# A change to a kernel

A Trainium2 kernel in raw Bass. Each change is traced through the code before it is run; then its result is given, and at the end why.

## The kernel

This version passes the check below. Parts that the changes do not touch are left out, as marked.

~~~python
from contextlib import ExitStack
import numpy as np
# ... lines 3 to 8 stand in the diff
ACT = mybir.ActivationFunctionType
AX = mybir.AxisListType
P = 128
NSEQ, S, D = 64, 64, 256
H, HD = 16, 16
MLP = 1024
BS = 8
NB = NSEQ // BS
BT = BS * S
NT = BT // P
KT = D // P
MC = MLP // P
PAIRS = P // (2 * HD)
PP = H // 4
VW = 4 * HD + 2
# ... lines 24 to 28 left out
COLS = {}
# ... lines 30 to 37 left out
    def __init__(self, attn, mlp, nxt, before_attn=None, before_mlp=None, late=False):
        self.attn, self.mlp, self.nxt = attn, mlp, nxt
        self.before_attn, self.before_mlp, self.late = before_attn, before_mlp, late
# ... lines 41 to 43 left out
    nxt = (2 * i + 1, 1, i) if last else (2 * i + 1, 0, i + 1)
# ... lines 45 to 47 left out
    step(Step((1, 0, 1), (0, 0, 0), (2, 1, 0), (0, 0), None, late=True))
# ... lines 49 to 56 left out
def wait(eng, sem, value):
    if isinstance(value, int) and value <= 0:
        return
    eng.wait_ge(sem, value)
def build(nc, a, out):
    with ExitStack() as ctx:
        def sb(name, shape, dt=F32):
            return ctx.enter_context(nc.sbuf_tensor(name, shape, dt))
        def sem(name):
            return ctx.enter_context(nc.semaphore(name))
        def sems(name):
            return [sem(f"{name}_l0"), sem(f"{name}_l1")]
        ident = sb("ident", [P, P])
        identb = sb("identb", [P, P], BF16)
# ... lines 71 to 79 stand in the diff
        carrier = sb("carrier", [P, 1])
        bk_par = sb("bk_par", [P, 2])
        half_neg = sb("half_neg", [P, NT])
        condT = sb("condT", [P, KT, NSEQ])
        siluT = sb("siluT", [P, KT, NSEQ])
        col1 = sb("col1", [P, 8])
# ... lines 86 to 97 stand in the diff
        rstd_a = sb("rstd_a", [P, NT])
        qexp = sb("qexp", [P, KT, BS, PAIRS, S])
        kpar = sb("kpar", [P, KT, 2, BT])
        vals = sb("vals", [P, BS, PP, VW])
        probs = sb("probs", [P, 4, H // 2 * S])
        probsT = sb("probsT", [P, 2, H // 2 * S])
# ... lines 104 to 106 left out
        attnT = sb("attnT", [P, KT, BT])
        gated_a = sb("gated_a", [P, 2, D])
# ... lines 109 to 117 stand in the diff
        rstd_m = sb("rstd_m", [P, NT])
        hid = sb("hid", [P, MC, BT])
# ... lines 120 to 127 stand in the diff
        bank_l = [ctx.enter_context(nc.psum_tensor(f"bank_l{i}", [P, 512], F32)) for i in range(2)]
        q_bank, k_bank = (bank_t[0], bank_s[0]), (bank_t[1], bank_s[1])
        v_at = (bank_o[1][:, 0:D], bank_o[1][:, D:2 * D], bank_t[0][:, 0:D], bank_t[1][:, 0:D])
        gate_dram = nc.dram_tensor("gate_table", [2, NSEQ, D], F32, kind="Internal").ap()
        const_loaded, cond_loaded, cols_loaded = sem("const_loaded"), sem("cond_loaded"), sem("cols_loaded")
        rows_loaded, wada_loaded, wad1_loaded = sem("rows_loaded"), sem("wada_loaded"), sem("wad1_loaded")
        wqkv_loaded, wproj_loaded, w1_loaded, w2_loaded = sems("wqkv_loaded"), sems("wproj_loaded"), sems("w1_loaded"), sems("w2_loaded")
        zeroed, setup_dve, setup_exp = sem("zeroed"), sem("setup_dve"), sem("setup_exp")
        bk_ready, pool_const = sem("bk_ready"), sem("pool_const")
        silu_ready, mods_done, gates_done, fold_done = sem("silu_ready"), sem("mods_done"), sem("gates_done"), sem("fold_done")
        tables_ready, gates_ready = sem("tables_ready"), sem("gates_ready")
        x_loaded, gate_a_loaded, gate_m_loaded = sem("x_loaded"), sem("gate_a_loaded"), sem("gate_m_loaded")
        pad_loaded, pad_ready = sem("pad_loaded"), sem("pad_ready")
        stored = sem("stored")
# ... lines 142 to 147 stand in the diff
        scores_done, max_done, shifted, probs_ready = sem("scores_done"), sem("max_done"), sem("shifted"), sem("probs_ready")
        probsT_done, probsT_ready, pv_done, recip_done = sem("probsT_done"), sem("probsT_ready"), sem("pv_done"), sem("recip_done")
# ... lines 150 to 155 stand in the diff
        stats_done_m, aggr_done_m, var_done_m, rstd_done_m, xn_done_m = sem("stats_done_m"), sem("aggr_done_m"), sem("var_done_m"), sem("rstd_done_m"), sem("xn_done_m")
        xnT_done_m, mod_mul_m, mod_add_m = sem("xnT_done_m"), sem("mod_mul_m"), sem("mod_add_m")
        up_done, gelu_done, down_done = sem("up_done"), sem("gelu_done"), sem("down_done")
        res_m_ready, mlp_out = sems("res_m_ready"), sems("mlp_out")
        down_gated = sem("down_gated")
        down_read = [down_gated, mlp_out[1]]
        x_v = a["x"].rearrange("(b t p) d -> b p t d", t=NT, p=P)
        out_v = out.rearrange("(b t p) d -> b p t d", t=NT, p=P)
        gate_v = gate_dram.rearrange("g (b t s) d -> g b s t d", t=NT, s=2)
        def col(name, k=0):
            at = COLS[name][0] + k
            return cols[:, at:at + 1]
        def row(name):
            return rows[:, ROWS.index(name), :]
        block = ctx.enter_context(nc.Block())
# ... lines 171 to 227 stand in the diff
        def _(pe):
            seen = set()
            def first_use(sem_, value=16):
# ... lines 231 to 274 stand in the diff
                        wait(pe, pad_ready, b + 1)
                    wait(pe, q_act, 4 * n + 4)
                    wait(pe, q_dve, 4 * n + 4)
                    wait(pe, k_act, 2 * n + 2)
                    wait(pe, k_dve, 2 * n + 2)
                if s >= 2:
                    wait(pe, shifted, BS * n + s - 1)
                bank = bank_s[s % 2]
                mask = causal[:, :] if l == 0 else pad_bf[:, s * S:(s + 1) * S]
                pe.matmul(bank[:, :].rearrange("p (g k) -> p g k", k=S), identb[:, :], mask.unsqueeze(1).to_broadcast([P, H // 2, S]), start=True, stop=False)
                for j in range(KT):
                    for u in range(2):
                        pp = 2 * j + u
                        mm = pe.matmul(bank[:, pp * P:(pp + 1) * P].rearrange("p (e k) -> p e k", e=2), qexp[:, j, s, 2 * u:2 * u + 2, :].rearrange("p a q -> p (a q)"),
                                       kpar[:, j, :, s * S:(s + 1) * S], start=False, stop=(pp == PP - 1))
                mm.then_inc(scores_done, 1)
# ... lines 291 to 300 left out
            def pv(n, l, s, before):
# ... lines 302 to 305 left out
                if s % 2 == 0:
                    if s >= 2:
                        wait(pe, proj_read[l], NT * before[2] + s // 2)
                    elif before[0] is not None:
                        wait(pe, proj_read[before[0]], NT * (before[1] + 1))
                for pp in range(PP):
                    mm = pe.matmul(bank_o[s % 2][:, pp * VW:(pp + 1) * VW], probsT[:, s % 2, pp * P:(pp + 1) * P], vals[:, s, pp, :], start=True, stop=True)
                mm.then_inc(pv_done, 1)
# ... lines 314 to 316 left out
            def project(n, l, t):
                first_use(wproj_loaded[l])
                wait(pe, attnT_ready, BS * n + 2 * t + 2)
                for k in range(KT):
# ... lines 321 to 335 stand in the diff
                    if t < 2:
                        wait(pe, gelu_done, MC * (m + 1))
                    else:
                        wait(pe, down_read[l], NT * b + t - 1)
                for c in range(first, end):
                    mm = pe.matmul(bank_l[t % 2][:, 0:D], hid[:, c, t * P:(t + 1) * P], w2[l][:, c, :], start=(c == 0), stop=(c == MC - 1))
                if end == MC:
                    mm.then_inc(down_done, 1)
            pe.wait_ge(silu_ready, 1)
            pe.wait_ge(wada_loaded, 16)
            for which, at in enumerate((1, 0, 4, 3)):
                for j in range(KT):
                    for k in range(KT):
                        c0 = at * D + j * P
                        o0 = (which * KT + j) * NSEQ
                        mm = pe.matmul(bank_s[0][:, o0:o0 + NSEQ], wada[:, k, c0:c0 + P], siluT[:, k, :], start=(k == 0), stop=(k == KT - 1))
# ... lines 352 to 368 left out
            def step(st):
# ... lines 370 to 385 left out
                for s in (0, 1):
                    scores(n, l, b, s)
                if isinstance(n, int) and n == 0:
                    first_use(wproj_loaded[1])
                    for k in range(KT):
                        mm = pe.matmul(bank_l[1][:, 0:D], bv_wide[:, k, :], wproj[1][:, k, :], start=(k == 0), stop=(k == KT - 1))
                    mm.then_inc(fold_done, 1)
                if st.mlp:
# ... lines 394 to 405 stand in the diff
                    for s in (2 * g - 2, 2 * g - 1):
                        pv(n, l, s, before)
                    if st.mlp and g == 1:
                        up(m, lm, 6)
                    elif st.mlp and g == 2:
                        down(m, lm, bm, 1, 0, 4)
                    elif st.mlp:
# ... lines 413 to 444 left out
        def _(dve):
            def stats(n, x, arrived, st_, mv, ve, done, aggr, var, read):
                for t in range(NT):
                    arrived(t)
                    dve.bn_stats(st_[:, t, :], x[:, t, :]).then_inc(done, 1)
                wait(dve, done, NT * (n + 1))
                wait(dve, read, NT * n)
                dve.memset(carrier[:, :], 0.0)
                for t in range(NT):
# ... lines 454 to 471 stand in the diff
                    dve.tensor_tensor(tmp, src, factor, ALU.mult).then_inc(mul, 1)
                for k in range(KT):
# ... lines 474 to 495 stand in the diff
                for pr in (2, 3):
                    r = slice(32 * pr, 32 * pr + 32)
                    dst, src = qexp[r, j, :, pr, :], q_bank[j][r, :].rearrange("p (s q) -> p s q", q=S)
                    if l == 0:
                        i = dve.tensor_copy(dst, src)
                    else:
                        i = dve.tensor_scalar(dst, src, cols[r, COLS["bq"][0] + j:COLS["bq"][0] + j + 1], None, ALU.add)
                    i.then_inc(q_dve, 1)
            def keys(n, l):
                wait(dve, qk_done, 4 * n + 4)
# ... lines 506 to 530 left out
            def divide(n, s):
# ... lines 532 to 536 left out
                for b in range(2):
                    r = slice(b * S, (b + 1) * S)
                    src = bank[r, :, b * 2 * HD:(b + 1) * 2 * HD].rearrange("p a (e d) -> p a e d", e=2)
                    dve.tensor_tensor(attn_n[r, s % 2, :, :, :], src, recip[r, s % 2, :, :].unsqueeze(3).to_broadcast([S, PP, 2, HD]), ALU.mult).then_inc(attn_n_ready, 1)
            def add_projection(n, l, b, t):
                wait(dve, proj_done, NT * n + t + 1)
                if l == 0:
                    wait(dve, gate_a_loaded, 32 * (b + 1))
                    dve.tensor_tensor(gated_a[:, t % 2, :], bank_o[0][:, 0:D], gate_a[:, t, :], ALU.mult).then_inc(proj_gated, 1)
                    wait(dve, proj_gated, NT * b + t + 1)
                    src = gated_a[:, t % 2, :]
# ... lines 548 to 555 stand in the diff
                    wait(dve, gate_m_loaded, 32 * (b + 1))
# ... lines 557 to 568 stand in the diff
            dve.tensor_scalar(siluT[:, :, :], siluT[:, :, :], 1.0, None, ALU.add).then_inc(setup_dve, 1)
            dve.wait_ge(setup_dve, 1)
            dve.reciprocal(siluT[:, :, :], siluT[:, :, :]).then_inc(setup_dve, 1)
            dve.wait_ge(setup_dve, 2)
            dve.tensor_tensor(siluT[:, :, :], siluT[:, :, :], condT[:, :, :], ALU.mult).then_inc(silu_ready, 1)
            dve.wait_ge(zeroed, 2)
            for e in range(2):
# ... lines 576 to 582 stand in the diff
                dve.tensor_scalar(col1[:, 2 * i:2 * i + 2], cols[:, at:at + 2], 1.0, None, ALU.add).then_inc(setup_dve, 1)
            dve.wait_ge(setup_dve, 6)
            dve.wait_ge(mods_done, 1)
            n_tab = 6
            for norm, (g, be, sh) in enumerate((("g1", "be1", "bada_sh_a"), ("g2", "be2", "bada_sh_m"))):
                for k in range(KT):
                    sc_ps = bank_s[0][:, (2 * norm * KT + k) * NSEQ:(2 * norm * KT + k + 1) * NSEQ]
                    sh_ps = bank_s[0][:, ((2 * norm + 1) * KT + k) * NSEQ:((2 * norm + 1) * KT + k + 1) * NSEQ]
                    one = col1[:, 2 * norm + k:2 * norm + k + 1]
                    dve.tensor_scalar(mod_mul[:, 0, norm, k, :], sc_ps, one, col(g, k), ALU.add, ALU.mult).then_inc(setup_dve, 1)
                    dve.tensor_scalar(tmp_mod[:, k, norm * NSEQ:(norm + 1) * NSEQ], sc_ps, one, col(be, k), ALU.add, ALU.mult).then_inc(setup_dve, 1)
                    n_tab += 2
                    dve.wait_ge(setup_dve, n_tab)
                    i = dve.scalar_tensor_tensor(out=mod_add[:, 0, norm, k, :], in0=sh_ps, scalar=col(sh, k), in1=tmp_mod[:, k, norm * NSEQ:(norm + 1) * NSEQ],
                                                 op0=ALU.add, op1=ALU.add)
# ... lines 598 to 603 stand in the diff
                dve.tensor_tensor(gates[:, g, :], bank_o[0][0:NSEQ, g * D:(g + 1) * D], rows[0:NSEQ, ROWS.index(name), :], ALU.add).then_inc(gates_ready, 1)
            dve.wait_ge(mods_done, 2)
            for norm, sh in enumerate(("sh1_1", "sh2_1")):
                for k in range(KT):
                    sc_ps = bank_l[0][:, (2 * norm * KT + k) * NSEQ:(2 * norm * KT + k + 1) * NSEQ]
                    sh_ps = bank_l[0][:, ((2 * norm + 1) * KT + k) * NSEQ:((2 * norm + 1) * KT + k + 1) * NSEQ]
                    dve.tensor_scalar(mod_mul[:, 1, norm, k, :], sc_ps, col1[:, 4 + 2 * norm + k:5 + 2 * norm + k], None, ALU.add)
                    i = dve.tensor_scalar(mod_add[:, 1, norm, k, :], sh_ps, col(sh, k), None, ALU.add)
            i.then_inc(tables_ready, 1)
            dve.wait_ge(tables_ready, 2)
            def step(st):
                if st.mlp:
# ... lines 616 to 623 stand in the diff
                n, l, b = st.attn
                queries(n, l, 0)
                if l == 1:
                    pad_mask(n, b)
                if st.mlp:
                    stats_mlp(m, lm, bm)
# ... lines 630 to 640 stand in the diff
                    dve.wait_ge(fold_done, 1)
                    dve.tensor_tensor(row("bproj_1"), bank_l[1][:, 0:D], row("bproj_1"), ALU.add).then_inc(tables_ready, 1)
                for g in range(1, BS // 2):
                    shift(n, 2 * g)
                    shift(n, 2 * g + 1)
# ... lines 646 to 671 stand in the diff
            def queries(n, l, j):
                wait(act, qk_done, 4 * n + 2 * j + 1)
                wait(act, scores_done, BS * n)
                for pr in (0, 1):
                    r = slice(32 * pr, 32 * pr + 32)
                    bias = 0.0 if l == 0 else cols[r, COLS["bq"][0] + j:COLS["bq"][0] + j + 1]
                    act.activation(qexp[r, j, :, pr, :], q_bank[j][r, :].rearrange("p (s q) -> p s q", q=S), ACT.Identity, bias=bias).then_inc(q_act, 1)
            def keys(n, l):
                wait(act, qk_done, 4 * n + 2)
                for e, name in enumerate(("even", "odd")):
                    bias = 0.0 if l == 0 else bk_par[:, e:e + 1]
                    act.activation(kpar[:, 0, e, :], k_bank[0][:, :], ACT.Identity, bias=bias, scale=col(name)).then_inc(k_act, 1)
            def values(n, t):
                wait(act, v_done, NT * n + max(t + 1, 2))
                wait(act, pv_done, BS * n)
                src = v_at[t][0:S, :].rearrange("p (a b e d) -> p a b e d", a=PP, b=2, e=2)
                for e in range(2):
                    dst = vals[e * S:(e + 1) * S, 2 * t, :, 0:4 * HD].rearrange("p a (b e d) -> p a b e d", b=2, e=2)
                    act.activation(dst[:, :, :, e, :], src[:, :, :, e, :], ACT.Copy).then_inc(v_act, 1)
# ... lines 691 to 693 left out
            def read_probsT(n, s):
                wait(act, probsT_done, BS * n + s + 1)
                wait(act, pv_done, BS * n + s - 1)
                act.activation(probsT[:, s % 2, :], bank_t[s % 2][:, :], ACT.Copy).then_inc(probsT_ready, 1)
            def read_attnT(n, s):
                wait(act, attn_nT_done, BS * n + s + 1)
                if s == 0:
                    wait(act, proj_done, NT * n)
# ... lines 702 to 721 stand in the diff
                n, l, b = st.attn
                queries(n, l, 0)
                keys(n, l)
                queries(n, l, 1)
# ... lines 726 to 731 stand in the diff
                exps(n, 1)
                for g in range(1, BS // 2):
                    read_probsT(n, 2 * g - 2)
# ... lines 735 to 740 stand in the diff
                    read_attnT(n, 2 * g - 2)
                    read_attnT(n, 2 * g - 1)
                    if st.mlp and g == 1:
# ... lines 744 to 751 stand in the diff
            def rstd(n, ve, out_, var, xn_done, done):
# ... lines 753 to 781 stand in the diff
                    rstd(m, ve_m, rstd_m, var_done_m, xn_done_m, rstd_done_m)
# ... lines 783 to 793 stand in the diff
def by_pair_parity(w):
    w = np.asarray(w)
# ... lines 796 to 837 left out
~~~

## The check

Each version is built for the chip and then run in the instruction-level simulator with its race detector on. The run must end, and the outputs must be finite and agree with the reference within bounds. A version can fail by a data race, a semaphore race, a deadlock, NaN or inf, wrong values, a read of memory that it has not written, or a refusal by the build. The simulator fills memory that was never written with NaN and refuses most reads of bytes that still belong to an earlier tile.

## Change 1, to the kernel above

~~~diff
--- before.py
+++ after.py
@@ -3,6 +3,7 @@
 import concourse.bass as bass
 from concourse import mybir
 F32 = mybir.dt.float32
+F32R = mybir.dt.float32r
 BF16 = mybir.dt.bfloat16
 U8 = mybir.dt.uint8
 ALU = mybir.AluOpType
@@ -71,9 +72,9 @@
         causal = sb("causal", [P, S], BF16)
         cols = sb("cols", [P, NCOLS])
         rows = sb("rows", [P, len(ROWS), D])
-        wqkv = [sb(f"wqkv{l}", [P, KT, 3 * D]) for l in range(2)]
+        wqkv = [[sb(f"wqkv{l}_{part}", [P, KT, 3 * D], F32R) for part in ("hi", "lo")] for l in range(2)]
         wproj = [sb(f"wproj{l}", [P, KT, D]) for l in range(2)]
-        w1 = [sb(f"w1_{l}", [P, KT, MLP]) for l in range(2)]
+        w1 = [[sb(f"w1_{l}_{part}", [P, KT, MLP], F32R) for part in ("hi", "lo")] for l in range(2)]
         w2 = [sb(f"w2_{l}", [P, MC, D]) for l in range(2)]
         mod_mul = sb("mod_mul", [P, 2, 2, KT, NSEQ])
         mod_add = sb("mod_add", [P, 2, 2, KT, NSEQ])
@@ -86,12 +87,10 @@
         gates = sb("gates", [NSEQ, 2, D])
         x_in = [sb("x_in", [P, NT, D]), sb("x_mid", [P, NT, D])]
         x_attn = [sb(f"x_attn{l}", [P, NT, D]) for l in range(2)]
-        x_out = sb("x_out", [P, NT, D])
-        mlp_dst = [x_in[1], x_out]
+        xn = sb("xn", [P, NT, D])
+        xm = [sb(f"xm_{part}", [P, KT, BT], F32R) for part in ("hi", "lo")]
+        gate_bias = sb("gate_bias", [P, 2, D])
         gate_a = sb("gate_a", [P, NT, D])
-        res_a = sb("res_a", [P, NT, D])
-        xn_a = sb("xn_a", [P, NT, D])
-        xmT_a = sb("xmT_a", [P, KT, BT])
         stats_a_buf = sb("stats_a", [P, NT, 6])
         mv_a = sb("mv_a", [P, NT, 2])
         ve_a = sb("ve_a", [P, NT])
@@ -109,9 +108,6 @@
         pad_u8 = sb("pad_u8", [P, BT], U8)
         pad_bf = sb("pad_bf", [P, BT], BF16)
         gate_m = sb("gate_m", [P, NT, D])
-        res_m = sb("res_m", [P, NT, D])
-        xn_m = sb("xn_m", [P, NT, D])
-        xmT_m = sb("xmT_m", [P, KT, BT])
         stats_m = sb("stats_m", [P, NT, 6])
         mv_m = sb("mv_m", [P, NT, 2])
         ve_m = sb("ve_m", [P, NT])
@@ -120,8 +116,18 @@
         gated_m = sb("gated_m", [P, 2, D])
         tmp_mod = sb("tmp_mod", [P, 2, BT])
         wada = hid[:, 0:6, :].rearrange("p a b -> p (a b)").rearrange("p (k n) -> p k n", k=KT)
-        wad1 = xmT_m[:, :, :].rearrange("p k n -> p (k n)").rearrange("p (k n) -> p k n", k=KT)
+        wad1 = probsT[:, :, :].rearrange("p k n -> p (k n)").rearrange("p (k n) -> p k n", k=KT)
         wad2 = attnT[:, :, :].rearrange("p k n -> p (k n)").rearrange("p (k n) -> p k n", k=KT)
+        stage_wqkv = [[x_in[1][:, :, :].rearrange("p t d -> p (t d)")[:, 0:3 * D], x_attn[1][:, :, :].rearrange("p t d -> p (t d)")[:, 0:3 * D]],
+                      [hid[:, 4:7, :].rearrange("p a b -> p (a b)")[:, k * 3 * D:(k + 1) * 3 * D] for k in range(KT)]]
+        stage_w1 = [[hid[:, 2 * k:2 * k + 2, :].rearrange("p a b -> p (a b)") for k in range(KT)],
+                    [hid[:, 0:2, :].rearrange("p a b -> p (a b)"), x_attn[1][:, :, :].rearrange("p t d -> p (t d)")]]
+        def attn_in(l, b):
+            return x_in[1 if isinstance(b, int) and b == 1 else l]
+        def attn_to(l, b):
+            return x_attn[0 if isinstance(b, int) and b == NB - 1 else l]
+        def mlp_to(l, b):
+            return x_in[1] if l == 0 else attn_to(l, b)
         bank_s = [ctx.enter_context(nc.psum_tensor(f"bank_s{i}", [P, 512], F32)) for i in range(2)]
         bank_t = [ctx.enter_context(nc.psum_tensor(f"bank_t{i}", [P, 512], F32)) for i in range(2)]
         bank_o = [ctx.enter_context(nc.psum_tensor(f"bank_o{i}", [P, 512], F32)) for i in range(2)]
@@ -142,6 +148,8 @@
         stats_done_a, var_done_a, rstd_done_a, xn_done_a = sem("stats_done_a"), sem("var_done_a"), sem("rstd_done_a"), sem("xn_done_a")
         aggr_done_a = sem("aggr_done_a")
         xnT_done_a, mod_mul_a, mod_add_a = sem("xnT_done_a"), sem("mod_mul_a"), sem("mod_add_a")
+        hi_done_a, lo_done_a, hi_done_m, lo_done_m = sem("hi_done_a"), sem("lo_done_a"), sem("hi_done_m"), sem("lo_done_m")
+        wqkv_hi, wqkv_lo, w1_hi, w1_lo = sems("wqkv_hi"), sems("wqkv_lo"), sems("w1_hi"), sems("w1_lo")
         qk_done, v_done = sem("qk_done"), sem("v_done")
         q_act, q_dve, k_act, k_dve = sem("q_by_act"), sem("q_by_dve"), sem("k_by_act"), sem("k_by_dve")
         v_act, v_dve = sem("v_by_act"), sem("v_by_dve")
@@ -150,6 +158,7 @@
         attn_n_ready, attn_nT_done, attnT_ready = sem("attn_n_ready"), sem("attn_nT_done"), sem("attnT_ready")
         proj_done = sem("proj_done")
         res_a_ready, attn_out = sems("res_a_ready"), sems("attn_out")
+        block1_ready = sem("block1_ready")
         proj_gated = sem("proj_gated")
         proj_read = [proj_gated, attn_out[1]]
         bias_a, bias_m = sem("gated_bias_a"), sem("gated_bias_m")
@@ -171,57 +180,67 @@
         @block.sync
         def _(sp):
             def load_x(b):
-                sp.dma_start(x_in[0][:, :, :], x_v[b]).then_inc(x_loaded, 16)
+                sp.dma_start(attn_in(0, b)[:, :, :], x_v[b]).then_inc(x_loaded, 16)
             def load_gate(which, dst, b, loaded):
                 for s in range(2):
                     src = gate_v[which, b, s]
                     sp.dma_start(dst[s * S:(s + 1) * S, :, :], src.unsqueeze(0).to_broadcast([S, NT, D])).then_inc(loaded, 8 * 2)
             def load_pad(at):
                 sp.dma_start(pad_u8[:, :], a["pad"][bass.ds(at, BT)].unsqueeze(0).to_broadcast([P, BT])).then_inc(pad_loaded, 16)
+            def load_stage(stages, name, loaded):
+                for k in range(KT):
+                    sp.dma_start(stages[k], a[name][k * P:(k + 1) * P, :]).then_inc(loaded, 16)
             sp.dma_start(condT[:, :, :], a["condT"].rearrange("(k p) n -> p k n", p=P)).then_inc(cond_loaded, 16)
             sp.dma_start(cols[:, :], a["cols"]).then_inc(cols_loaded, 16)
             sp.dma_start(ident[:, :], a["ident"]).then_inc(const_loaded, 16)
             load_x(0)
             sp.dma_start(wada, a["wada"].rearrange("(k p) n -> p k n", p=P)).then_inc(wada_loaded, 16)
-            sp.dma_start(wqkv[0][:, :, :], a["wqkv0"].rearrange("(k p) n -> p k n", p=P)).then_inc(wqkv_loaded[0], 16)
+            load_stage(stage_wqkv[0], "wqkv0", wqkv_loaded[0])
             sp.dma_start(identb[:, :], a["identb"]).then_inc(const_loaded, 16)
             sp.dma_start(causal[:, :], a["causal"]).then_inc(const_loaded, 16)
             sp.dma_start(rows[:, :, :], a["rows"].unsqueeze(0).to_broadcast([P, len(ROWS), D])).then_inc(rows_loaded, 16)
             sp.dma_start(wad1, a["wad1"].rearrange("(k p) n -> p k n", p=P)).then_inc(wad1_loaded, 16)
             sp.dma_start(wad2, a["wad2"].rearrange("(k p) n -> p k n", p=P)).then_inc(wad1_loaded, 16)
             for l in range(2):
-                if l:
-                    sp.dma_start(wqkv[l][:, :, :], a[f"wqkv{l}"].rearrange("(k p) n -> p k n", p=P)).then_inc(wqkv_loaded[l], 16)
                 sp.dma_start(wproj[l][:, :, :], a[f"wproj{l}"].rearrange("(k p) n -> p k n", p=P)).then_inc(wproj_loaded[l], 16)
-                sp.dma_start(w1[l][:, :, :], a[f"w1_{l}"].rearrange("(k p) n -> p k n", p=P)).then_inc(w1_loaded[l], 16)
                 sp.dma_start(w2[l][:, :, :], a[f"w2_{l}"].rearrange("(k p) n -> p k n", p=P)).then_inc(w2_loaded[l], 16)
+            sp.wait_ge(mods_done, 1)
+            sp.wait_ge(gates_done, 1)
+            load_stage(stage_w1[0], "w1_0", w1_loaded[0])
+            load_stage(stage_wqkv[1], "wqkv1", wqkv_loaded[1])
             sp.wait_ge(gates_ready, 2)
             sp.dma_start(gate_dram.rearrange("g s d -> s g d"), gates[:, :, :]).then_inc(stored, 16)
             sp.wait_ge(stored, 16)
             load_gate(0, gate_a, 0, gate_a_loaded)
             load_gate(1, gate_m, 0, gate_m_loaded)
+            sp.wait_ge(wqkv_lo[0], KT)
+            load_x(1)
+            load_pad(0)
+            sp.wait_ge(w1_lo[0], KT)
+            load_stage(stage_w1[1], "w1_1", w1_loaded[1])
             def step(st):
                 if st.attn:
                     _, l, b = st.attn
                     more = not (isinstance(b, int) and b == NB - 1)
-                    if st.nxt and st.nxt[1] == 1:
-                        wait(sp, pad_ready, st.nxt[2])
-                    if l == 0 and more:
-                        wait(sp, res_a_ready[0], NT * (b + 1))
-                        load_x(b + 1)
-                    if st.nxt and st.nxt[1] == 1:
-                        load_pad(st.nxt[2] * BT)
                 if st.mlp:
                     _, lm, bm = st.mlp
                     if lm == 1:
                         wait(sp, mlp_out[1], NT * (bm + 1))
-                        sp.dma_start(out_v[bm], x_out[:, :, :]).then_inc(stored, 16)
+                        sp.dma_start(out_v[bm], attn_to(1, bm)[:, :, :]).then_inc(stored, 16)
                 if st.attn and l == 0 and more:
-                    wait(sp, proj_gated, NT * (b + 1))
+                    wait(sp, attn_out[0], NT * (b + 1))
+                    if isinstance(b, int) and b == 0:
+                        load_x(2)
+                    elif not (isinstance(b, int) and b == 1):
+                        load_x(b + 1)
                     load_gate(0, gate_a, b + 1, gate_a_loaded)
+                if st.attn and l == 1 and more:
+                    wait(sp, pad_ready, b + 1)
                 if st.mlp and lm == 0 and not (isinstance(bm, int) and bm == NB - 1):
                     wait(sp, down_gated, NT * (bm + 1))
                     load_gate(1, gate_m, bm + 1, gate_m_loaded)
+                if st.attn and l == 1 and more:
+                    load_pad((b + 1) * BT)
             schedule(sp, step)
             sp.wait_ge(stored, 16 * (NB + 1))
         @block.tensor
@@ -231,44 +250,49 @@
                 if sem_.name not in seen:
                     seen.add(sem_.name)
                     pe.wait_ge(sem_, value)
-            def norm_transposes(which, n, xn, xn_done, done, banks, free):
+            def norm_transposes(n, xn_done, done, banks, free):
                 wait(pe, xn_done, NT * (n + 1))
                 for k in range(KT):
                     free(k)
                     for t in range(NT):
                         mm = pe.transpose(banks[k][:, t * P:(t + 1) * P], xn[:, t, k * P:(k + 1) * P], ident[:, :])
                     mm.then_inc(done, 1)
+            def split_products(out_, lhs, rhs):
+                terms = ((0, 0), (1, 0), (0, 1))
+                passes = [(k, w, x) for w, x in terms[:2] for k in range(KT)] + [(k, *terms[2]) for k in range(KT)]
+                for i, (k, w, x) in enumerate(passes):
+                    mm = pe.matmul(out_, lhs(k, w, x), rhs(k, w, x), start=(i == 0), stop=(i == len(passes) - 1))
+                return mm
             def transposes_a(n, after_step=None):
                 def free(k):
                     if after_step is not None:
                         wait(pe, shifted, BS * after_step + 7 + k)
-                norm_transposes("a", n, xn_a, xn_done_a, xnT_done_a, bank_s, free)
+                norm_transposes(n, xn_done_a, xnT_done_a, bank_s, free)
             def transposes_m(m):
                 def free(k):
                     if m_before[0] is not None:
                         lp, bp = m_before[0]
                         wait(pe, down_read[lp], NT * bp + 3 + k)
-                norm_transposes("m", m, xn_m, xn_done_m, xnT_done_m, bank_l, free)
+                norm_transposes(m, xn_done_m, xnT_done_m, bank_l, free)
             m_before = [None]
             def qkv(n, l):
-                first_use(wqkv_loaded[l])
-                wait(pe, mod_add_a, KT * (n + 1))
+                first_use(wqkv_hi[l], KT)
+                first_use(wqkv_lo[l], KT)
+                wait(pe, hi_done_a, KT * (n + 1))
                 wait(pe, mod_mul_a, KT * (n + 1))
                 for j in range(KT):
                     for c, bank in enumerate((q_bank[j], k_bank[j])):
-                        for k in range(KT):
-                            at = c * D + j * P
-                            mm = pe.matmul(bank[:, :], wqkv[l][:, k, at:at + P], xmT_a[:, k, :], start=(k == 0), stop=(k == KT - 1))
-                        mm.then_inc(qk_done, 1)
+                        at = c * D + j * P
+                        if j == 0 and c == 0:
+                            wait(pe, lo_done_a, KT * (n + 1))
+                        split_products(bank[:, :], lambda k, w, x: wqkv[l][w][:, k, at:at + P], lambda k, w, x: xm[x][:, k, :]).then_inc(qk_done, 1)
                 for t in range(NT):
                     if t == 2:
                         wait(pe, q_act, 4 * n + 2)
                         wait(pe, q_dve, 4 * n + 2)
                     if t == 3:
                         wait(pe, k_act, 2 * n + 2)
-                    for k in range(KT):
-                        mm = pe.matmul(v_at[t], xmT_a[:, k, t * P:(t + 1) * P], wqkv[l][:, k, 2 * D:3 * D], start=(k == 0), stop=(k == KT - 1))
-                    mm.then_inc(v_done, 1)
+                    split_products(v_at[t], lambda k, w, x: xm[x][:, k, t * P:(t + 1) * P], lambda k, w, x: wqkv[l][w][:, k, 2 * D:3 * D]).then_inc(v_done, 1)
             def scores(n, l, b, s):
                 if s == 0:
                     if l == 1:
@@ -321,15 +345,15 @@
                     mm = pe.matmul(bank_o[0][:, 0:D], attnT[:, k, t * P:(t + 1) * P], wproj[l][:, k, :], start=(k == 0), stop=(k == KT - 1))
                 mm.then_inc(proj_done, 1)
             def up(m, l, c):
-                first_use(w1_loaded[l])
+                first_use(w1_hi[l], KT)
+                first_use(w1_lo[l], KT)
                 if c == 0:
-                    wait(pe, mod_add_m, KT * (m + 1))
+                    wait(pe, hi_done_m, KT * (m + 1))
+                    wait(pe, lo_done_m, KT * (m + 1))
                     wait(pe, mod_mul_m, KT * (m + 1))
                 if c >= 2:
                     wait(pe, gelu_done, MC * m + c - 1)
-                for k in range(KT):
-                    mm = pe.matmul(bank_l[c % 2][:, :], w1[l][:, k, c * P:(c + 1) * P], xmT_m[:, k, :], start=(k == 0), stop=(k == KT - 1))
-                mm.then_inc(up_done, 1)
+                split_products(bank_l[c % 2][:, :], lambda k, w, x: w1[l][w][:, k, c * P:(c + 1) * P], lambda k, w, x: xm[x][:, k, :]).then_inc(up_done, 1)
             def down(m, l, b, t, first=0, end=MC):
                 first_use(w2_loaded[l])
                 if first == 0:
@@ -394,12 +418,13 @@
                     for c in range(MC // 2):
                         up(m, lm, c)
                 for g in range(1, BS // 2):
-                    for s in (2 * g, 2 * g + 1):
-                        scores(n, l, b, s)
+                    scores(n, l, b, 2 * g)
+                    if st.mlp and g == 1:
+                        up(m, lm, 4)
+                    scores(n, l, b, 2 * g + 1)
                     for s in (2 * g - 2, 2 * g - 1):
                         probs_transposes(n, s)
                     if st.mlp and g == 1:
-                        up(m, lm, 4)
                         up(m, lm, 5)
                     elif st.mlp:
                         down(m, lm, bm, 0 if g == 2 else 2, 0, MC if g == 2 else 4)
@@ -454,18 +479,13 @@
                     dve.bn_aggr(mv[:, t, :], st_[:, t, :]).then_inc(aggr, 1)
                 wait(dve, aggr, NT * (n + 1))
                 dve.tensor_scalar(ve[:, :], mv[:, :, 1], EPS, None, ALU.add).then_inc(var, 1)
-            def normalise(n, x, mv, rstd, xn, rstd_done, xnT_done, done):
+            def normalise(n, x, mv, rstd, rstd_done, done):
                 wait(dve, rstd_done, n + 1)
-                wait(dve, xnT_done, KT * n)
                 for t in range(NT):
                     dve.tensor_scalar(xn[:, t, :], x[:, t, :], mv[:, t, 0:1], rstd[:, t:t + 1], ALU.subtract, ALU.mult).then_inc(done, 1)
-            def modulate(n, l, b, norm, banks, xmT, xnT_done, mul, add):
+            def modulate(n, l, b, norm, banks, xnT_done, mul, add):
                 for k in range(KT):
                     wait(dve, xnT_done, KT * n + k + 1)
-                    if norm == 1:
-                        wait(dve, up_done, MC * n)
-                    else:
-                        wait(dve, v_done, NT * n)
                     src = banks[k][:, :].rearrange("p (s q) -> p s q", q=S)
                     tmp = tmp_mod[:, k, :].rearrange("p (s q) -> p s q", q=S)
                     factor = mod_mul[:, l, norm, k, bass.ds(BS * b, BS)].unsqueeze(2).to_broadcast([P, BS, S])
@@ -474,22 +494,32 @@
                     wait(dve, mul, KT * n + k + 1)
                     tmp = tmp_mod[:, k, :].rearrange("p (s q) -> p s q", q=S)
                     term = mod_add[:, l, norm, k, bass.ds(BS * b, BS)].unsqueeze(2).to_broadcast([P, BS, S])
-                    dve.tensor_tensor(xmT[:, k, :].rearrange("p (s q) -> p s q", q=S), tmp, term, ALU.add).then_inc(add, 1)
+                    dve.tensor_tensor(tmp, tmp, term, ALU.add).then_inc(add, 1)
+            def rest(n, hi, lo):
+                for k in range(KT):
+                    wait(dve, hi, KT * n + k + 1)
+                    dve.tensor_tensor(xm[1][:, k, :], tmp_mod[:, k, :], xm[0][:, k, :].bitcast(F32), ALU.subtract).then_inc(lo, 1)
+            def weights_rest(stages, w, hi, lo):
+                for k in range(KT):
+                    dve.wait_ge(hi, k + 1)
+                    dve.tensor_tensor(w[1][:, k, :], stages[k], w[0][:, k, :].bitcast(F32), ALU.subtract).then_inc(lo, 1)
             def stats_a(n, l, b):
                 def arrived(t):
                     if l == 0:
                         wait(dve, x_loaded, 16 * (b + 1))
                     else:
                         wait(dve, mlp_out[0], NT * b + t + 1)
-                stats(n, x_in[l], arrived, stats_a_buf, mv_a, ve_a, stats_done_a, aggr_done_a, var_done_a, xn_done_a)
-            def normalise_a(n, l):
-                normalise(n, x_in[l], mv_a, rstd_a, xn_a, rstd_done_a, xnT_done_a, xn_done_a)
+                stats(n, attn_in(l, b), arrived, stats_a_buf, mv_a, ve_a, stats_done_a, aggr_done_a, var_done_a, xn_done_a)
+            def normalise_a(n, l, b, m=-1):
+                wait(dve, xnT_done_m, KT * (m + 1))
+                normalise(n, attn_in(l, b), mv_a, rstd_a, rstd_done_a, xn_done_a)
             def modulate_a(n, l, b):
-                modulate(n, l, b, 0, bank_s, xmT_a, xnT_done_a, mod_mul_a, mod_add_a)
+                modulate(n, l, b, 0, bank_s, xnT_done_a, mod_mul_a, mod_add_a)
             def stats_mlp(m, l, b):
-                stats(m, x_attn[l], lambda t: wait(dve, attn_out[l], NT * b + t + 1), stats_m, mv_m, ve_m, stats_done_m, aggr_done_m, var_done_m, xn_done_m)
-            def normalise_mlp(m, l):
-                normalise(m, x_attn[l], mv_m, rstd_m, xn_m, rstd_done_m, xnT_done_m, xn_done_m)
+                stats(m, attn_to(l, b), lambda t: wait(dve, attn_out[l], NT * b + t + 1), stats_m, mv_m, ve_m, stats_done_m, aggr_done_m, var_done_m, xn_done_m)
+            def normalise_mlp(m, l, b, n):
+                wait(dve, xnT_done_a, KT * (n + 1))
+                normalise(m, attn_to(l, b), mv_m, rstd_m, rstd_done_m, xn_done_m)
             def queries(n, l, j):
                 wait(dve, qk_done, 4 * n + 2 * j + 1)
                 wait(dve, scores_done, BS * n)
@@ -548,8 +578,20 @@
                 else:
                     src = bank_o[0][:, 0:D]
                 wait(dve, res_a_ready[l], NT * b + t + 1)
-                wait(dve, res_m_ready[l], NT * b)
-                dve.tensor_tensor(x_attn[l][:, t, :], src, res_a[:, t, :], ALU.add).then_inc(attn_out[l], 1)
+                if isinstance(n, int) and n == 1:
+                    dve.tensor_tensor(src, src, attn_in(l, b)[:, t, :], ALU.add).then_inc(block1_ready, 1)
+                    return
+                if l == 0:
+                    wait(dve, mlp_out[0], NT * b)
+                elif isinstance(b, int) and b == NB - 1:
+                    dve.wait_ge(mlp_out[0], NT * NB)
+                else:
+                    wait(dve, stored, 16 * (b + 1))
+                dve.tensor_tensor(attn_to(l, b)[:, t, :], src, attn_in(l, b)[:, t, :], ALU.add).then_inc(attn_out[l], 1)
+            def take_place(t):
+                dve.wait_ge(block1_ready, t + 1)
+                dve.wait_ge(mlp_out[0], t + 1)
+                dve.tensor_copy(x_attn[0][:, t, :], gated_a[:, t % 2, :]).then_inc(attn_out[0], 1)
             def add_down(m, l, b, t):
                 wait(dve, down_done, NT * m + t + 1)
                 if l == 0:
@@ -557,12 +599,14 @@
                     dve.tensor_tensor(gated_m[:, t % 2, :], bank_l[t % 2][:, 0:D], gate_m[:, t, :], ALU.mult).then_inc(down_gated, 1)
                     wait(dve, down_gated, NT * b + t + 1)
                     src = gated_m[:, t % 2, :]
-                    wait(dve, res_a_ready[1], NT * b)
+                    if isinstance(b, int) and b == 0:
+                        dve.wait_ge(block1_ready, t + 1)
+                    else:
+                        wait(dve, attn_out[1], NT * (b - 1) + t + 1)
                 else:
                     src = bank_l[t % 2][:, 0:D]
-                    wait(dve, stored, 16 * (b + 1))
                 wait(dve, res_m_ready[l], NT * b + t + 1)
-                dve.tensor_tensor(mlp_dst[l][:, t, :], src, res_m[:, t, :], ALU.add).then_inc(mlp_out[l], 1)
+                dve.tensor_tensor(mlp_to(l, b)[:, t, :], src, attn_to(l, b)[:, t, :], ALU.add).then_inc(mlp_out[l], 1)
             dve.memset(qexp[:, :, :, :, :], 0.0).then_inc(zeroed, 1)
             dve.memset(vals[:, :, :, :], 0.0).then_inc(zeroed, 1)
             dve.wait_ge(setup_exp, 1)
@@ -576,7 +620,7 @@
                 i = dve.memset(vals[e * S:(e + 1) * S, :, :, 4 * HD + e:4 * HD + e + 1], 1.0)
             i.then_inc(zeroed, 1)
             stats_a(0, 0, 0)
-            normalise_a(0, 0)
+            normalise_a(0, 0, 0)
             dve.wait_ge(cols_loaded, 16)
             for i, name in enumerate(("bada_sc_a", "bada_sc_m", "sc1_1", "sc2_1")):
                 at = COLS[name][0]
@@ -598,6 +642,8 @@
             i.then_inc(tables_ready, 1)
             dve.wait_ge(tables_ready, 1)
             modulate_a(0, 0, 0)
+            weights_rest(stage_wqkv[0], wqkv[0], wqkv_hi[0], wqkv_lo[0])
+            rest(0, hi_done_a, lo_done_a)
             dve.wait_ge(gates_done, 1)
             dve.wait_ge(rows_loaded, 16)
             for g, name in enumerate(("bada_gt_a", "bada_gt_m")):
@@ -616,8 +662,9 @@
                     m, lm, bm = st.mlp
                 if not st.attn:
                     stats_mlp(m, lm, bm)
-                    normalise_mlp(m, lm)
-                    modulate(m, lm, bm, 1, bank_l, xmT_m, xnT_done_m, mod_mul_m, mod_add_m)
+                    normalise_mlp(m, lm, bm, m)
+                    modulate(m, lm, bm, 1, bank_l, xnT_done_m, mod_mul_m, mod_add_m)
+                    rest(m, hi_done_m, lo_done_m)
                     for t in range(NT):
                         add_down(m, lm, bm, t)
                     return
@@ -630,11 +677,12 @@
                 queries(n, l, 1)
                 keys(n, l)
                 if st.mlp:
-                    normalise_mlp(m, lm)
+                    normalise_mlp(m, lm, bm, n)
                 for t in range(NT):
                     values(n, t)
                 if st.mlp:
-                    modulate(m, lm, bm, 1, bank_l, xmT_m, xnT_done_m, mod_mul_m, mod_add_m)
+                    modulate(m, lm, bm, 1, bank_l, xnT_done_m, mod_mul_m, mod_add_m)
+                    rest(m, hi_done_m, lo_done_m)
                 shift(n, 0)
                 shift(n, 1)
                 if isinstance(n, int) and n == 0:
@@ -646,26 +694,34 @@
                     if g == 2 and st.nxt and not st.late:
                         stats_a(*st.nxt)
                     if g == 3 and st.nxt and not st.late:
-                        normalise_a(st.nxt[0], st.nxt[1])
+                        normalise_a(*st.nxt, m if st.mlp else -1)
                     if st.mlp and g == 2:
                         add_down(m, lm, bm, 0)
+                        if lm == l == 0:
+                            take_place(0)
                     divide(n, 2 * g - 2)
                     divide(n, 2 * g - 1)
+                    add_projection(n, l, b, g - 1)
                     if st.mlp and g >= 2:
                         add_down(m, lm, bm, g - 1)
-                    add_projection(n, l, b, g - 1)
+                        if lm == l == 0:
+                            take_place(g - 1)
                 if st.nxt and not st.late:
                     modulate_a(*st.nxt)
                 divide(n, 6)
                 divide(n, 7)
+                if st.nxt and not st.late:
+                    rest(st.nxt[0], hi_done_a, lo_done_a)
+                add_projection(n, l, b, 3)
                 if st.mlp:
                     add_down(m, lm, bm, 3)
+                    if lm == l == 0:
+                        take_place(3)
                 if st.late:
                     stats_a(*st.nxt)
-                    normalise_a(st.nxt[0], st.nxt[1])
-                add_projection(n, l, b, 3)
-                if st.late:
+                    normalise_a(*st.nxt, m)
                     modulate_a(*st.nxt)
+                    rest(st.nxt[0], hi_done_a, lo_done_a)
             schedule(dve, step)
         @block.scalar
         def _(act):
@@ -702,20 +758,35 @@
                 act.activation(attnT[:, :, s * S:(s + 1) * S], bank_o[s % 2][:, OT0:OT0 + P].rearrange("p (k q) -> p k q", k=KT), ACT.Copy).then_inc(attnT_ready, 1)
             def gelu(m, l, c):
                 wait(act, up_done, MC * m + c + 1)
-                if c == 0:
+                if c == 0 and isinstance(m, int) and m == 0:
+                    act.wait_ge(w1_lo[0], KT)
+                    act.wait_ge(wqkv_lo[1], KT)
+                    act.wait_ge(w1_lo[1], KT)
+                elif c == 0:
                     wait(act, down_done, NT * m)
                 act.activation(hid[:, c, :], bank_l[c % 2][:, :], ACT.Gelu, bias=col(f"b1_{l}", c)).then_inc(gelu_done, 1)
+            def modulated_hi(n, add, hi):
+                for k in range(KT):
+                    wait(act, add, KT * n + k + 1)
+                    act.activation(xm[0][:, k, :], tmp_mod[:, k, :], ACT.Copy).then_inc(hi, 1)
+            def weights_hi(stages, w, loaded, hi):
+                act.wait_ge(loaded, 16 * KT)
+                for k in range(KT):
+                    act.activation(w[0][:, k, :], stages[k], ACT.Copy).then_inc(hi, 1)
             act.wait_ge(cond_loaded, 16)
             act.activation(siluT[:, :, :], condT[:, :, :], ACT.Exp, scale=-1.0).then_inc(setup_exp, 1)
             act.wait_ge(cols_loaded, 16)
             for e, name in enumerate(("even", "odd")):
                 act.activation(bk_par[:, e:e + 1], col("bk"), ACT.Identity, scale=col(name)).then_inc(bk_ready, 1)
+            weights_hi(stage_wqkv[0], wqkv[0], wqkv_loaded[0], wqkv_hi[0])
+            modulated_hi(0, mod_add_a, hi_done_a)
             act.wait_ge(bk_ready, 2)
             act.wait_ge(zeroed, 3)
             def step(st):
                 if st.mlp:
                     m, lm, bm = st.mlp
                 if not st.attn:
+                    modulated_hi(m, mod_add_m, hi_done_m)
                     for c in range(MC):
                         gelu(m, lm, c)
                     return
@@ -726,6 +797,7 @@
                 for t in range(NT):
                     values(n, t)
                 if st.mlp:
+                    modulated_hi(m, mod_add_m, hi_done_m)
                     for c in range(MC // 2):
                         gelu(m, lm, c)
                 exps(n, 0)
@@ -735,6 +807,10 @@
                     read_probsT(n, 2 * g - 1)
                     exps(n, 2 * g)
                     exps(n, 2 * g + 1)
+                    if isinstance(n, int) and n == 0 and g == 1:
+                        weights_hi(stage_w1[0], w1[0], w1_loaded[0], w1_hi[0])
+                    if isinstance(n, int) and n == 0 and g == 2:
+                        weights_hi(stage_wqkv[1], wqkv[1], wqkv_loaded[1], wqkv_hi[1])
                     if st.mlp and g == 1:
                         for c in (4, 5, 6):
                             gelu(m, lm, c)
@@ -744,8 +820,14 @@
                         gelu(m, lm, 7)
                 read_probsT(n, 6)
                 read_probsT(n, 7)
+                if st.nxt and not st.late:
+                    modulated_hi(st.nxt[0], mod_add_a, hi_done_a)
                 read_attnT(n, 6)
                 read_attnT(n, 7)
+                if isinstance(n, int) and n == 0:
+                    weights_hi(stage_w1[1], w1[1], w1_loaded[1], w1_hi[1])
+                if st.late:
+                    modulated_hi(st.nxt[0], mod_add_a, hi_done_a)
             schedule(act, step)
         @block.gpsimd
         def _(pool):
@@ -753,29 +835,25 @@
                 wait(pool, var, n + 1)
                 wait(pool, xn_done, NT * n)
                 pool.tensor_tensor(out_[:, :], ve[:, :], half_neg[:, :], ALU.pow).then_inc(done, 1)
-            def residual(l, b, kind, before):
-                x, res, gate, loaded, ready, gated, bias = (
-                    (x_in[l], res_a, gate_a, gate_a_loaded, res_a_ready, bias_a, row(f"bproj_{l}")) if kind == "a" else
-                    (x_attn[l], res_m, gate_m, gate_m_loaded, res_m_ready, bias_m, row(f"b2_{l}")))
-                if before:
-                    wait(pool, (attn_out if kind == "a" else mlp_out)[before[0]], NT * (before[1] + 1))
+            def residual(l, b, kind, xn_done, count):
+                x, gate, loaded, ready, gated, bias = ((attn_in(l, b), gate_a, gate_a_loaded, res_a_ready, bias_a, row(f"bproj_{l}")) if kind == "a" else
+                                                       (attn_to(l, b), gate_m, gate_m_loaded, res_m_ready, bias_m, row(f"b2_{l}")))
                 if l == 0:
                     wait(pool, loaded, 32 * (b + 1))
-                    for t in range(NT):
-                        pool.tensor_tensor(res[:, t, :], gate[:, t, :], bias, ALU.mult).then_inc(gated, 1)
-                    wait(pool, gated, NT * (b + 1))
-                if kind == "a" and l == 0:
-                    wait(pool, x_loaded, 16 * (b + 1))
-                elif kind == "a":
-                    wait(pool, mlp_out[0], NT * (b + 1))
-                else:
-                    wait(pool, attn_out[l], NT * (b + 1))
+                wait(pool, xn_done, count)
                 for t in range(NT):
-                    pool.tensor_tensor(res[:, t, :], x[:, t, :], res[:, t, :] if l == 0 else bias, ALU.add).then_inc(ready[l], 1)
+                    if l == 0:
+                        pool.tensor_tensor(gate_bias[:, t % 2, :], gate[:, t, :], bias, ALU.mult).then_inc(gated, 1)
+                        wait(pool, gated, NT * b + t + 1)
+                    pool.tensor_tensor(x[:, t, :], x[:, t, :], gate_bias[:, t % 2, :] if l == 0 else bias, ALU.add).then_inc(ready[l], 1)
             pool.memset(half_neg[:, :], -0.5).then_inc(pool_const, 1)
             pool.wait_ge(pool_const, 1)
             rstd(0, ve_a, rstd_a, var_done_a, xn_done_a, rstd_done_a)
             pool.wait_ge(rows_loaded, 16)
+            def weights_rest(stages, w, hi, lo):
+                for k in range(KT):
+                    pool.wait_ge(hi, k + 1)
+                    pool.tensor_tensor(w[1][:, k, :], stages[k], w[0][:, k, :].bitcast(F32), ALU.subtract).then_inc(lo, 1)
             def step(st):
                 if st.mlp:
                     m, lm, bm = st.mlp
@@ -783,11 +861,16 @@
                 if st.attn:
                     if isinstance(st.attn[0], int) and st.attn[0] == 2:
                         pool.wait_ge(tables_ready, 3)
-                    residual(st.attn[1], st.attn[2], "a", st.before_attn)
-                if st.mlp:
-                    residual(lm, bm, "m", st.before_mlp)
+                    residual(st.attn[1], st.attn[2], "a", xn_done_a, NT * (st.attn[0] + 1))
+                if st.mlp:
+                    residual(lm, bm, "m", xn_done_m, NT * (m + 1))
+                first = st.attn and isinstance(st.attn[0], int) and st.attn[0] == 0
                 if st.nxt:
                     rstd(st.nxt[0], ve_a, rstd_a, var_done_a, xn_done_a, rstd_done_a)
+                if first:
+                    weights_rest(stage_w1[0], w1[0], w1_hi[0], w1_lo[0])
+                    weights_rest(stage_wqkv[1], wqkv[1], wqkv_hi[1], wqkv_lo[1])
+                    weights_rest(stage_w1[1], w1[1], w1_hi[1], w1_lo[1])
             schedule(pool, step)
 def layer_columns(v):
     return np.asarray(v).reshape(-1, P).T
~~~

### Trace

1. Hunks in order.
 - F32R is defined; `wqkv` and `w1` become hi/lo F32R pairs. `x_out`, `res_*`, `xn_a/m` and `xmT_a/m` go; `xn`, `xm` (hi/lo) and `gate_bias` arrive.
 - `wad1` moves onto `probsT`. Staging views lie in `x_in[1]`, `x_attn[1]` and `hid`. `attn_in`, `attn_to` and `mlp_to` choose buffers.
 - New semaphores: hi/lo done, `wqkv_hi/lo`, `w1_hi/lo`, `block1_ready`.
 - SP: staged weight loads, with x, gate and pad loads moved.
 - PE: three-term `split_products`; `up(m, lm, 4)` moves between two scores.
 - DVE: in-place `tmp_mod`, `rest`, `weights_rest`, `take_place`, reordered adds.
 - ACT: `modulated_hi`, `weights_hi`, new waits in `gelu`.
 - Pool: in-place `residual`, `weights_rest`.

2. Space. Growth is 12288 (`wqkv`) + 16384 (`w1`) + 4096 + 8192 + 2048 = 43008 B; removal is 7 × 4096 = 28672 B, so the net is +14336 B per partition. Adding the printed tensors, with six rows and small hidden tensors estimated, gives about 210200 B. The Trainium skill's SBUF page puts usable space at about 208 KiB = 212992 B. Hidden declarations prevent an exact total, and the estimate fits narrowly.

3. Operands. `xm[0]` and `w[0]` are written as F32R by ACT Copy, `xm[1]` and `w[1]` as F32R by DVE or Pool. Every `split_products` operand pair is F32R on both sides, and its output is F32 PSUM of at most 512 columns. Start is only at i = 0 and stop at i = 5. The lambdas are called at once, so `at` and `t` are current. Pool touches SBUF only. Finite arithmetic: hi·hi + lo·hi + hi·lo.

4. Staging. `hid[:, 4:7, :]` has 1536 columns = 2 × 768. Does `hid` still hold `wada`? SP waits `mods_done` 1 and `gates_done` 1 first. `stage_wqkv[0]` fills `x_in[1]` and `x_attn[1]`; `load_x(1)` and the second use of `x_attn[1]` both follow `wait_ge(wqkv_lo[0], KT)`. `stage_w1[1]` reuses `hid[:, 0:2]` after `w1_lo[0]`. Each stage has two DMAs of 16 and ACT waits 32. `gelu(0,0)` waits all three lo counts before writing `hid`. Pool produces them at the end of step 0, from ACT hi copies in step 0, and no wait runs back to step 1.

5. `wad1` in `probsT`: [P, 2, 512] F32 has the same size as before. ACT first writes it after `probsT_done`, which PE posts behind its own `wad1` products. That closes.

6. Shared `xm`. Could `modulated_hi(nxt)` overwrite it while PE runs `up`? ACT has by then executed `gelu` 7, waiting `up_done` 8m+8. Could `modulated_hi(m)` overwrite qkv's operand? `values(n,3)` waits `v_done` 4n+4 first. DVE's lo write waits for hi, so it inherits both. These replace the removed `up_done`/`v_done` waits.

7. Shared `tmp_mod` and `xn`. ACT reads `tmp_mod` after `add`; the next `modulate` follows `rest`, which waits hi for both k. For `xn`, `normalise_mlp` waits `xnT_done_a` 2(n+1), and `normalise_a` waits `xnT_done_m` 2(m+1). At n = 0 the next normalise passes -1, giving 0, but `modulate_a(0,0,0)` already waited `xnT_done_a` 2.

8. Step 1, (1,0,1) with mlp (0,0,0). `attn_in(0,1)` is `x_in[1]`, which is also `mlp_to(0,0)`. The projection sum stays in `gated_a[t % 2]`. DVE order: projection 0; add_down 0, take 0, projection 1, add_down 1, take 1; projection 2, add_down 2, take 2; projection 3, add_down 3, take 3. Slot 0 is taken before projection 2 and slot 1 before projection 3. `add_down` waits `block1_ready` t+1, posted by the preceding projection; `take_place` waits `mlp_out[0]` t+1, so `x_attn[0]` is no longer needed. `attn_out[0]` reaches 8.

9. Middle trip: n = 2 (1,0) with mlp (0,1). `add_down(t)` overwrites `x_in[1]` after `attn_out[1]` t+1, and projection t precedes it on DVE. n = 3 projection writes `x_attn[0]` after `mlp_out[0]` 8. n = 4 writes `x_attn[1]` after `stored` 32, meaning gate table plus output 0. Last: block 7 of layer 1 goes to `x_attn[0]` after `mlp_out[0]` 32.

10. In-place Pool residual. It writes x after `xn_done` of the same step, so statistics and normalise have read it; the adds wait `res_*_ready`. `gate_bias` has two slots used by Pool alone, with a completion wait between product and sum.

11. Is `gate_m` reloaded too early? SP waits only `down_gated` 4(bm+1); that comes before DVE's wait for the fourth `res_m_ready`, and Pool now reads `gate_m[:, 3]` late. For bm = 0, SP has first waited `attn_out[0]` 8, hence take 3, hence `mlp_out[0]` 4, hence `res_m_ready` 4. For later bm with a non-late next, DVE passes `normalise_a`, waiting `rstd_done`; Pool's rstd follows its wait on `gated` for tile 3. The read is therefore complete before `add_down(3)`. bm = 7 loads nothing. `gate_a` waits `attn_out`, which implies the last residual.

12. x and pad counts. `load_x(1)` is issued after DVE's first block has passed its 16; `load_x(2)` waits `attn_out[0]` 4, after block 1's wait for 32. Step 1 loads none, and `load_x(3)` follows block 2. Pad b+1 is loaded after `pad_ready` b+1. No early increment can satisfy an earlier wait.

13. Deadlock. `up(m, lm, 4)` before score 3 needs `gelu` 2, which ACT runs before `exps(n,0)`. ACT's `modulated_hi(nxt)` sits after `read_probsT` 6 and 7, so DVE divides can proceed; DVE `rest` then waits hi, and projection 3 follows. `add_projection` now precedes `add_down` of the same tile. pv(4) needs `proj_read` 2, so projection t is issued promptly, while down t needs only read t-2. In the late step, normalise now follows projection 3. PE's tail order of late transposes and `project(3)` is left out, so that point stays open without printed evidence of a cycle.

14. Weighing. The riskiest new access is the `gate_m` reload against Pool's tile-3 product; `rstd_done`, behind Pool's `gated` wait, closes it. The hidden PE tail and the narrow space margin remain. Nothing printed fails, so the forecast is that the check is passed.

Verdict before the run: it passes the check (chance of passing: 75 in 100).

### Result

The version passed the check.

## Why change 1 passed

A near version failed with a data race:

~~~text
RaceCondition: Single-core race (core 0)
WRITE(x_attn0) without proper synchronization with prior op WRITE(x_attn0) which is DVE instruction #1700, but this WRITE is only synchronized with DVE instructions through #1699.
Prior Instruction I-5198 : DVE TensorTensor wait:S[mlp_out_l0]>=32 out=[dt.float32@x_attn0_set+256:[[1024, 128], [1, 256]]] in=[dt.float32@bank_o0_set:[[512, 128], [1, 256]], dt.float32@x_mid_set+256:[[1024, 128], [1, 256]]] op=AluOpType.add  update:S[attn_out_l1]++1
Current Instruction I-5204 : DVE TensorCopy wait:S[mlp_out_l0]>=2 out=[dt.float32@x_attn0_set+256:[[1024, 128], [1, 256]]] in=[dt.float32@gated_a_set+256:[[512, 128], [1, 256]]]  update:S[attn_out_l0]++1
~~~

From that version to this one:

~~~diff
--- before.py
+++ after.py
@@ -698,5 +698,5 @@
                     if st.mlp and g == 2:
                         add_down(m, lm, bm, 0)
-                        if lm == l:
+                        if lm == l == 0:
                             take_place(0)
                     divide(n, 2 * g - 2)
@@ -705,5 +705,5 @@
                     if st.mlp and g >= 2:
                         add_down(m, lm, bm, g - 1)
-                        if lm == l:
+                        if lm == l == 0:
                             take_place(g - 1)
                 if st.nxt and not st.late:
@@ -716,5 +716,5 @@
                 if st.mlp:
                     add_down(m, lm, bm, 3)
-                    if lm == l:
+                    if lm == l == 0:
                         take_place(3)
                 if st.late:
~~~

The easiest place to break is `take_place`, whose two waits were built for a single step. It copies `gated_a` into `x_attn[0]` after `block1_ready` t+1 and `mlp_out[0]` t+1. That suits attention (1, 0, 1) beside MLP (0, 0, 0), where block 1's sum is parked in `gated_a` until add_down(t) has read block 0's rows of `x_attn[0]`.

The guard `if lm == l == 0:` keeps it to that step. The near version's `if lm == l:` also matches layer 1 beside layer 1. By the counts that is the last attention, (15, 1, 7), beside MLP (1, 6); its schedule line is left out, but the message agrees. Prior I-5198 waits `mlp_out_l0` >= 32, the branch `dve.wait_ge(mlp_out[0], NT * NB)`, and adds tile 1 from `bank_o0` and `x_mid` into `attn_to(1, 7)`, which is `x_attn[0]`. Current I-5204 copies `gated_a` slot 1 over those same bytes. Its wait of 2 was met long before, so nothing covers DVE instruction #1700.

The rule comes from the message: a write on DVE needs synchronization with that engine's earlier write of those bytes. Tile 0's copy was not reported, likely because later waits already covered that write. Stale values reaching block 7's MLP is likely too, but not run.

On a chip. No chip run of this version is shown, and a pass in the simulator leaves that open.

The trace in hindsight. Step 8 comes closest to the decisive place: it orders projection, add_down and take for step 1 and gets both slots right. It does not ask in which other steps `take_place` would run, and step 9, which sends block 7 of layer 1 to `x_attn[0]`, does not test the guard there. Step 14 ranks the `gate_m` reload as riskiest, while the near run failed at `take_place`.

Step 2's total of about 210200 B rested on estimated shapes, and step 13 on PE's left-out tail. The result settles both for this build and simulator: the tensors fit and no deadlock occurs.

To carry over. When a special-case copy is guarded by a comparison of layers, list every step of the schedule that satisfies the guard, and check that its absolute wait values still order it against the other writers of its destination there.
